# A change to a kernel

A Trainium2 kernel in raw Bass. Each change is traced through the code before it is run; then its result is given, and at the end why.

## The inputs

The reference program's inputs, by name, type and shape:

~~~text
x: float32 [2, 512, 512]
ctx_2048: float32 [2, 1024, 512]
mask_BxS2_bk0: bool [2, 1024]
mask_BxS2_ff1: float32 [2, 1024]
L0_attn_Wq: float32 [512, 512]
L0_attn_Wk: float32 [512, 512]
L0_attn_Wv: float32 [512, 512]
L0_attn_Wo: float32 [512, 512]
L0_ffn_gate_weight: float32 [16, 512]
L0_ffn_e_score_correction_bias: float32 [16]
L0_ffn_gate_proj: float32 [16, 352, 512]
L0_ffn_up_proj: float32 [16, 352, 512]
L0_ffn_down_proj: float32 [16, 512, 352]
L0_ffn_shared_gate_w: float32 [704, 512]
L0_ffn_shared_up_w: float32 [704, 512]
L0_ffn_shared_down_w: float32 [512, 704]
L1_attn_w_in: float32 [3072, 512]
L1_attn_w_out: float32 [512, 2048]
L1_attn_rms_w: float32 [512]
L1_xattn_Wq: float32 [512, 512]
L1_xattn_bq: float32 [512]
L1_xattn_Wk: float32 [512, 512]
L1_xattn_bk: float32 [512]
L1_xattn_Wv: float32 [512, 512]
L1_xattn_bv: float32 [512]
L1_xattn_Wqf: float32 [64, 32]
L1_xattn_Wkf: float32 [64, 32]
L1_xattn_Wo: float32 [512, 512]
L1_xattn_bo: float32 [512]
L1_ffn_w_shared1: float32 [512, 352]
L1_ffn_w_shared2: float32 [352, 512]
L1_ffn_w1: float32 [8, 512, 352]
L1_ffn_w2: float32 [8, 352, 512]
L1_ffn_w_router: float32 [512, 8]
~~~

## The kernel

This version passes the check below. Parts that the changes do not touch are left out, as marked.

~~~python
from contextlib import ExitStack
import concourse.bass as bass
from concourse import mybir
F32 = mybir.dt.float32
F32R = mybir.dt.float32r
BF16 = mybir.dt.bfloat16
I32 = mybir.dt.int32
U8 = mybir.dt.uint8
ALU = mybir.AluOpType
ACT = mybir.ActivationFunctionType
AX = mybir.AxisListType
P = 128
# ... lines 13 to 25 left out
class Signal:
    def __init__(self, sem):
        self.sem, self.value, self.by, self.planned, self.raised = sem, {}, {}, 0, {}
    def plan(self, key, by=1):
        assert key not in self.value, key
        self.planned += by
        self.value[key], self.by[key] = self.planned, by
    def after(self, *key):
        return self.sem, self.value[key]
    def up(self, *key):
        step = 16 if self.by[key] >= 16 else 1
        self.raised[key] = self.raised.get(key, 0) + step
        assert self.raised[key] <= self.by[key], key
        return self.sem, step
class Chain:
    def __init__(self, sem):
        self.sem, self.n = sem, 0
    def up(self):
        self.n += 1
        return self.sem, 1
    def now(self):
        return self.sem, self.n
class Kernel:
    def __init__(self, nc, t, ctx):
        self.nc, self.t, self.ctx = nc, t, ctx
        self.pe, self.act, self.dve, self.pool, self.sp = nc.tensor, nc.scalar, nc.vector, nc.gpsimd, nc.sync
        self.signals = {}
        self.d = Chain(ctx.enter_context(nc.semaphore("dve_chain")))
        self.g = Chain(ctx.enter_context(nc.semaphore("pool_chain")))
        self.bank = [ctx.enter_context(nc.psum_tensor(f"bank{i}", [P, 512], F32)) for i in range(8)]
    def event(self, name, stage=""):
        name = name if name in SHARED or not stage else f"{stage}_{name}"
        if name not in self.signals:
            self.signals[name] = Signal(self.ctx.enter_context(self.nc.semaphore(name)))
        return self.signals[name]
    def constants(self, t):
        e = self.pool
        self.ones, self.earlier = self.sb("ones", [P], BF16), self.sb("earlier", [P], BF16)
        self.upto, self.full, self.number = self.sb("upto", [16, 16]), self.sb("full", [7]), self.sb("number", [64])
        self.s_zeros, self.s_cleared, s_ones = self.event("zeros"), self.event("cleared"), self.event("ones")
        self.s_zeros.plan(())
        tiles = (6 * NTOK + 16 * (P - 1)) // P
        self.clearings = [(at, min(2, tiles - at)) for at in range(0, tiles, 2)]
        self.s_cleared.plan((), 16 * len(self.clearings))
        s_ones.plan(())
        e.memset(self.ones[:, :], 1.0)
        e.memset(self.earlier[:, :], 1.0)
        e.memset(self.upto[:, :, :], 1.0).then_inc(*s_ones.up())
        e.iota(self.full[:, :], pattern=[[P, 7]], base=P, channel_multiplier=0, allow_small_or_imprecise_dtypes=True)
        e.iota(self.number[:, :], pattern=[[1, 64]], base=0, channel_multiplier=0, allow_small_or_imprecise_dtypes=True)
        e.wait_ge(*s_ones.after())
        e.affine_select(out=self.earlier[:, :], in_=self.earlier[:, :], compare_op=ALU.is_ge, fill=0.0, base=-1,
                        pattern=[[1, P]], channel_multiplier=-1)
        e.affine_select(out=self.upto[:, :, :], in_=self.upto[:, :, :], compare_op=ALU.is_ge, fill=0.0, base=0,
                        pattern=[[1, 16], [-1, 16]], channel_multiplier=0).then_inc(*self.g.up())
        self.made = self.g.now()
        self.table = self.nc.dram_tensor("table", [tiles * P, D], F32).ap()
        self.pe_loaded = [self.pe.alloc_register(f"loaded{i}") for i in range(8)]
        self.pe_registers = [[self.pe.alloc_register(f"tile{g}_{i}") for i in range(8)] for g in range(2)]
        self.pool_loaded = [self.pool.alloc_register(f"expert_loaded{i}") for i in range(4)]
        self.sp_loaded = [self.sp.alloc_register(f"need_loaded{i}") for i in range(8)]
        self.sp_registers = [self.sp.alloc_register(f"need{i}") for i in range(8)]
        self.pool_registers = [self.pool.alloc_register(f"expert{i}") for i in range(5)]
    def context_ahead(self, ctxT):
        self.craw = self.sb("m_craw", [KD, SC], scope=self.ahead)
        self.s_context = [self.event(f"c{i}", "m") for i in range(2)]
        for s in self.s_context:
            s.plan((0,), 16)
        self.fetch_context = lambda: [self.sp.dma_start(self.craw[:, 2 * i:2 * i + 2, :], ctxT[0, :, 2 * i:2 * i + 2, :]).then_inc(
            *s.up(0)) for i, s in enumerate(self.s_context)]
    def clear_rows(self, zeros, at, n):
        self.sp.dma_start(self.table[at * P:(at + n) * P, :].rearrange("(n p) d -> p n d", p=P), zeros[:, :].rearrange(
# ... lines 98 to 106 stand in the diff
def product(pe, out, lhs, rhs, first=True, last=True, check=True):
    n = len(lhs)
    for i, ((lh, ll), (rh, rl)) in enumerate(zip(lhs, rhs)):
        for j, (a, b) in enumerate(((lh, rh), (lh, rl), (ll, rh))):
            m = pe.matmul(out, a, b, start=first and i == 0 and j == 0, stop=last and i == n - 1 and j == 2,
                          skip_group_check=not check)
    return m
def low_part(dve, lo, src, hi, scale=None, bias=None):
    hi = hi.bitcast(F32)
    if bias is not None:
        return dve.scalar_tensor_tensor(out=lo, in0=src, scalar=bias, in1=hi, op0=ALU.add, op1=ALU.subtract)
    if scale is not None:
        return dve.scalar_tensor_tensor(out=lo, in0=src, scalar=scale, in1=hi, op0=ALU.mult, op1=ALU.subtract)
    return dve.tensor_tensor(lo, src, hi, ALU.subtract)
class Norm:
    def __init__(self, k, name, sb, y=None, rms=None, banks=None):
        self.k, self.name, self.rms, self.banks = k, name, rms, banks or [i % 4 for i in range(NT)]
        n, self.roots = NT, 1 if rms is None else 2
        self.stats, self.moments, self.var = k.stats, sb("moments", [n]), sb("var", [self.roots * n])
        self.inverse, self.u = sb("inv", [self.roots * n]), sb("u", [self.roots * n])
        self.inv = self.inverse[:, (self.roots - 1) * n:]
        self.y = [sb(f"y{i}", [D])[:, :] for i in range(4)] if y is None else y
        self.slots, self.small_bank = min(n, len(self.y)), 6
        self.s_y, self.s_t, self.s_hi, self.s_lo = (k.event(f"n_{x}") for x in ("y", "t", "hi", "lo"))
        self.s_shift, self.s_x, self.s_w = k.event("shift", "n"), k.event("moved", "n"), k.event("rms", "n")
        for i in range(n):
            for s in (self.s_y, self.s_t, self.s_hi, self.s_lo):
                s.plan((name, i))
        if rms is not None:
            self.w, self.ln, self.shift = sb("w", [KD]), sb("ln", [n]), sb("shift", [n])
            self.s_shift.plan((name,))
            self.s_x.plan((name,))
            self.s_w.plan((name,), 16)
    def sp(self):
        if self.rms is not None:
            self.k.sp.dma_start(self.w[:, :], self.rms).then_inc(*self.s_w.up(self.name))
    def _inverse_root(self, ts):
        e, d = self.k.dve, self.k.d
        each = lambda a: a.rearrange("p (r t) -> p r t", r=self.roots)[:, :, ts]
        v, u, i, inverse = map(each, (self.var[:, :], self.u[:, :], self.small(0, self.roots), self.inverse[:, :]))
        e.tensor_scalar(i.bitcast(I32), v.bitcast(I32), 1, None, ALU.logical_shift_right).then_inc(*d.up())
        e.wait_ge(*d.now())
        e.tensor_scalar(i.bitcast(I32), i.bitcast(I32), -1.0, float(0x5F3759DF), ALU.mult, ALU.add).then_inc(*d.up())
        e.wait_ge(*d.now())
        for n in range(3):
            e.scalar_tensor_tensor(out=u, in0=i, scalar=-0.5, in1=v, op0=ALU.mult, op1=ALU.mult).then_inc(*d.up())
            e.wait_ge(*d.now())
            e.scalar_tensor_tensor(out=u, in0=u, scalar=1.0, in1=i, op0=ALU.mult, op1=ALU.mult).then_inc(*d.up())
            e.wait_ge(*d.now())
            e.scalar_tensor_tensor(out=i if n < 2 else inverse, in0=u, scalar=1.5, in1=i, op0=ALU.add,
                                   op1=ALU.mult).then_inc(*d.up())
            e.wait_ge(*d.now())
    def centre(self, i):
        e, X = self.k.dve, self.k.X
        if i >= self.slots:
            e.wait_ge(*self.s_t.after(self.name, i - self.slots))
        e.tensor_scalar(self.y[i % self.slots], X[:, i, :], self.moments[:, i:i + 1], self.inv[:, i:i + 1],
                        ALU.subtract, ALU.mult).then_inc(*self.s_y.up(self.name, i))
    def small(self, n, of=1):
        return self.k.bank[self.small_bank][:, n * NT:(n + of) * NT]
    def dve_head(self, ts=slice(0, NT)):
        e, d = self.k.dve, self.k.d
        even, odd = self.stats[:, ts, 1:3], self.stats[:, ts, 4:6]
        half, sums, twice, var, dif, mean = (x[:, ts] for x in (*(self.small(n) for n in (2, 3, 4, 5)), self.u[:, 0:NT],
                                                                self.moments[:, :]))
        e.wait_ge(*d.now())
        e.tensor_copy(half, even[:, :, 0]).then_inc(*d.up())
        e.tensor_copy(sums, even[:, :, 1]).then_inc(*d.up())
        e.wait_ge(*d.now())
# ... lines 176 to 211 left out
    def dve(self):
        self.dve_head()
        for i in range(self.slots):
            self.centre(i)
        for i in range(NT):
            self.dve_low(i)
            if i + self.slots < NT:
                self.centre(i + self.slots)
    def dve_half(self):
        self.dve_head()
        for i in range(TT):
            self.centre(i)
        if self.rms is not None:
            self.dve_shift()
            self.k.dve.wait_ge(*self.s_w.after(self.name))
        for i in range(TT):
            self.dve_low(i)
        for i in range(TT, self.slots):
            self.centre(i)
    def dve_parted(self, rest):
        self.dve_head(slice(0, TT))
        for i in range(TT):
            self.centre(i)
        for i in range(TT):
            self.dve_low(i)
        rest()
    def dve_second(self):
        self.small_bank = 7
        self.dve_head(slice(TT, NT))
        for i in range(TT, self.slots):
            self.centre(i)
    def dve_rest(self, i):
        self.dve_low(i)
        if i - TT + self.slots < NT:
            self.centre(i - TT + self.slots)
    def act_tile(self, i):
        e, ts, src = self.k.act, slice(i * P, i * P + P), self._turned(i)
        e.wait_ge(*self.s_t.after(self.name, i))
        if self.rms is None:
            m = e.activation(self.k.YH[:, :, ts], src, ACT.Copy)
        else:
            for c in range(KD):
                m = e.activation(self.k.YH[:, c, ts], src[:, c, :], ACT.Copy, scale=self.w[:, c:c + 1])
        m.then_inc(*self.s_hi.up(self.name, i))
    def act_half(self, meanwhile):
        meanwhile()
        if self.rms is not None:
            self.k.act.wait_ge(*self.s_w.after(self.name))
        for i in range(TT):
            self.act_tile(i)
    def act(self, meanwhile=lambda: None, then=lambda i: None):
        meanwhile()
        for i in range(NT):
            self.act_tile(i)
            then(i)
    def pe_tile(self, i):
        e = self.k.pe
        e.wait_ge(*self.s_y.after(self.name, i))
        if i >= 4:
            e.wait_ge(*self.s_lo.after(self.name, i - 4))
        for c in range(KD):
            m = e.transpose(self.k.bank[self.banks[i]][:, c * P:(c + 1) * P],
                            self.y[i % self.slots][:, c * P:(c + 1) * P], self.k.ident[:, :])
        m.then_inc(*self.s_t.up(self.name, i))
    def dve_mingled(self):
        self.dve_head()
        for i in range(TT):
            self.centre(i)
        for i in range(TT):
            self.dve_low(i)
# ... lines 282 to 288 stand in the diff
                self.k.warm(2)
    def pe_behind(self, i):
        before = [x for x in range(i) if self.banks[x] == self.banks[i]]
        if before:
            self.k.pe.wait_ge(*self.s_lo.after(self.name, before[-1]))
# ... lines 294 to 300 stand in the diff
                then(i - lag)
            self.pe_tile(i)
            self.k.warm(2)
        if then is not None:
            for i in range(NT - lag, NT):
# ... lines 306 to 312 stand in the diff
    def pool_tile(self, i):
        e, X = self.k.pool, self.k.X
        if i == 0:
            e.wait_ge(*self.s_shift.after(self.name))
        e.wait_ge(*self.s_y.after(self.name, i))
        m = e.tensor_scalar(X[:, i, :], X[:, i, :], self.ln[:, i:i + 1], self.shift[:, i:i + 1], ALU.mult, ALU.add)
        if i == NT - 1:
            m.then_inc(*self.s_x.up(self.name))
class Attention:
    SLOTS, SR, TR, OB = 3, 4, 3, 7
    E_AT = [0, 128, 384, 768]
    CHUNKS = [[(3, 0)], [(2, 0), (0, 384)], [(1, 0)]]
    P_AT = [0, 512, 1024, 896]
    TCHUNKS = [[(0, 0)], [(1, 0), (3, 384)], [(2, 0)]]
    P_CHUNK = [(0, 512), (512, 512), (1024, 256)]
    STEPS = 4
    def __init__(self, k, name, w_qkv, w_out, heads, qtiles, hd, rotary=None, rms=None):
        self.k, self.name, self.w_qkv, self.w_out = k, name, w_qkv, w_out
        self.heads, self.qtiles, self.hd, self.rotary = heads, qtiles, hd, rotary
        self.scale = float(hd) ** -0.5
        self.scope = s = ExitStack()
        sb = lambda nm, shape, dt=F32: k.sb(f"{name}_{nm}", shape, dt, s)
        self.kt, self.vt, self.wt = qtiles, qtiles + 1, qtiles + 2
        self.WH, self.WL = sb("WH", [2 * qtiles + 2, KD, P], F32R), sb("WL", [2 * qtiles + 2, KD, P], F32R)
        self.raw = sb("raw", [2, KD, P])
        self.QH, self.QL = sb("QH", [qtiles, NTOK], F32R), sb("QL", [qtiles, NTOK], F32R)
        if rotary is None:
            self.QS, self.KS = sb("QS", [heads, NTOK], F32R), sb("KS", [heads, NTOK], F32R)
        else:
            self.KH, self.KL = sb("KH", [heads, NTOK], F32R), sb("KL", [heads, NTOK], F32R)
            self.cos_sin = sb("cos_sin", [2, T])
        self.VH, self.VL = sb("VH", [heads, NT, P], F32R), sb("VL", [heads, NT, P], F32R)
        self.E = [sb(f"E{i}", [1280]) for i in range(self.SLOTS)]
        PHL = sb("PHL", [4, 1280], F32R)
        self.PH, self.PL = [PHL[:, i, :] for i in range(2)], [PHL[:, 2 + i, :] for i in range(2)]
        self.top, self.total, self.inv = (sb(x, [self.SLOTS, 4]) for x in ("top", "total", "inv"))
        self.f, self.g = ([sb(f"{x}{i}", [T], F32R)[:, :] for i in range(2)] for x in "fg")
        self.causal = sb("causal", [T], BF16)
        if rotary is None:
            self.zeros = sb("zeros", [D])
        self.norm = Norm(k, name, lambda nm, shape: sb(f"n_{nm}", shape),
                         [self.E[i][:, a * D:(a + 1) * D] for i in range(self.SLOTS) for a in range(2)], rms)
        self.head_rows = [(h, slice(h * hd, h * hd + hd)) for h in range(heads)]
        self.queries = [qtiles - 1] + list(range(qtiles - 1))
        self.per_step = [(b, r, h) for b in range(B) for r in self.queries for h in range(heads)]
        self.J = len(self.per_step)
        self.jobs = [(j,) + job for j in range(self.STEPS) for job in self.per_step]
        K, V = self.kt, self.vt
        if rotary is None:
            self.FIRST = [[("P", K, 0)], [("P", 0, 0)], [("P", V, 0)], [("T", 0)]]
            self.FILL = [[("P", K, 1), ("O", 2, -1), ("O", 3, -1)], [("P", 0, 1)], [("P", V, 1)],
                         [("O", 4, -1), ("O", 5, -1), ("T", 1)],
                         [("P", K, 0, 1), ("O", 6, -1), ("O", 7, -1)], [("P", 0, 0, 1)], [("P", V, 0, 1)],
                         [("O", 0), ("O", 1), ("T", 0, 1)]]
            self.SPLIT = {2: (K, 1), 3: (0, 1), 5: (V, 1), 6: (self.wt, 0)}
            self.LEAD = {K: 3, 0: 4, V: 2, self.wt: 2}
            self.NORM = {-2: [4, 5], -1: [6, 7]}
        else:
            self.FIRST = [[("P", K, 0)], [("P", 3, 0)], [("P", V, 0)], [("T", 0), ("P", 0, 0)]]
            self.FILL = [[("P", 1, 0)], [("P", 2, 0)], [("P", K, 1)], [("O", 4, -1), ("O", 5, -1)],
                         [("P", 3, 1)], [("O", 6, -1), ("O", 7, -1)], [("P", V, 1)], [("T", 1), ("P", 0, 1)],
                         [("P", 1, 1)], [("P", 2, 1)], [("P", K, 0, 1)], [("O", 0), ("O", 1)], [("P", 3, 0, 1)],
                         [("O", 2), ("O", 3)], [("P", V, 0, 1)], [("T", 0, 1), ("P", 0, 0, 1)]]
            self.SPLIT = {4: (K, 1), 5: (self.wt, 0), 6: (self.wt + 1, 0), 7: (self.wt + 2, 0), 8: (self.wt + 3, 0),
                          9: (3, 1), 10: (V, 1), 11: (0, 1), 12: (1, 1), 13: (2, 1)}
            self.LEAD = {}
            self.NORM = {m: [NT + m] for m in range(-TT, 0)}
        self.begin, self.M = -len(self.FIRST), len(self.jobs)
        self.VALUES = -2
        self.loops = range(self.begin, self.M + max(n for n, of in enumerate(self.FILL) for x in of if x[-1] == -1) + 1)
        self.plan()
    def fill(self, m):
        if m < 0:
            return [(x[0], 0) + x[1:] for x in self.FIRST[m - self.begin]] if m >= self.begin else []
# ... lines 387 to 395 left out
    def split(self, m):
        if m < self.begin:
            return [(0, self.kt), (0, self.queries[0])]
        if m < 0:
            rest = [self.vt] + list(range(self.qtiles - 1))
            return [(0, rest[m - self.begin])] if m - self.begin < len(rest) else []
# ... lines 402 to 407 left out
    def plan(self):
# ... lines 409 to 422 left out
        for m in [self.begin - 1] + list(self.loops):
            for x in self.split(m):
                self.loads.setdefault(m - (self.LEAD.get(x[1], 1) if m >= 0 else 1), []).append(x)
        self.s_zero.plan((N,))
        if self.rotary is not None:
            self.s_cs.plan((N,), 16)
        self.raw_slot, self.raw_free, split = {}, {}, []
        for m in [self.begin - 1] + list(self.loops):
# ... lines 431 to 436 left out
        self.shared_moves = [x for m in range(self.begin, 0) for x in self.projected(m)] if self.rotary is None else []
        self.slot, self.free, self.fill_bank, self.score_bank = {}, {}, {}, {}
        freed, ring, self.staged = [[], []], 0, {}
        for m in self.loops:
            for ci in range(3):
                if 0 <= m < self.M:
                    self.score_bank[m, ci], ring = ring % self.SR, ring + 1
            for x in self.fill(m):
                if m < 0 and len(self.fill_bank) < 4:
                    self.fill_bank[x] = 4 + len(self.fill_bank)
                else:
                    self.fill_bank[x], ring = ring % self.SR, ring + 1
                if x[0] == "P":
# ... lines 450 to 465 left out
                    if self.rotary is not None:
# ... lines 467 to 472 left out
                elif x[0] == "T":
# ... lines 474 to 492 left out
    def moves(self, j, c, b):
        s, hd, a = self.slot[j, c, b], self.hd, slice(b * T, b * T + T)
        f, g = self.f[s], self.g[s]
        if self.rotary is None:
# ... lines 497 to 507 left out
    def sp(self, entry):
# ... lines 509 to 511 left out
        for x in self.split(self.begin - 1):
            self._load(x)
        if self.rotary is not None:
            e.dma_start(self.cos_sin[:, :, :], self.rotary).then_inc(*self.s_cs.up(N))
        self.norm.sp()
        for x in self.split(self.begin):
            self._load(x)
        e.wait_ge(*self.s_zero.after(N))
        for m in self.loops:
            for x in self.loads.get(m, []):
                self._load(x)
            for x in self.projected(m - 2 if self.rotary is not None else m):
# ... lines 524 to 527 left out
            if self.rotary is not None:
                for x in self.projected(m):
                    self._turn(x)
            elif 2 <= m < 2 + len(self.k.clearings):
# ... lines 532 to 554 left out
    def pool(self, entry):
# ... lines 556 to 558 left out
        if self.rotary is None:
# ... lines 560 to 569 left out
        if self.rotary is not None:
            e.wait_ge(*self.norm.s_y.after(N, TT - 1))
        for x in self.split(self.begin - 1):
            self._pool_weights(*x)
        if self.rotary is not None:
            e.wait_ge(*self.s_cs.after(N))
        for m in self.loops:
            if self.rotary is not None:
# ... lines 578 to 598 left out
    def act(self, entry):
# ... lines 600 to 603 left out
        for m in self.loops:
            for x in self.split(m):
                self._act_weights(*x)
            if 2 <= m < self.M + 2:
                for ci, (at, size) in enumerate(self.P_CHUNK):
                    bank = self.k.bank[self.SR + (3 * (m - 2) + ci) % self.TR]
# ... lines 610 to 621 left out
            if self.rotary is not None and m >= 0:
                self._act_rotated(m - 1)
            self._act_fill(m)
            if self.rotary is not None and m == self.VALUES:
                self._act_rotated(m - 2)
            if m < 0:
# ... lines 628 to 631 left out
                for i in self.NORM.get(m, []):
                    self.norm.act_tile(i)
            if self.rotary is not None and m == self.VALUES:
# ... lines 635 to 647 left out
    def _act_first_weights(self):
        for x in self.split(self.begin - 1):
# ... lines 650 to 657 left out
    def _act_fill(self, m):
        e, N = self.k.act, self.name
        for x in self.fill(m):
# ... lines 661 to 681 left out
            if self.rotary is not None:
# ... lines 683 to 686 left out
    def dve(self, entry, loaded=None):
# ... lines 688 to 695 left out
        if self.rotary is not None:
            e.wait_ge(*self.s_cs.after(N))
        e.wait_ge(*self.s_zero.after(N))
        for m in self.loops:
            if m == self.M and self.rotary is None:
# ... lines 701 to 715 left out
            if self.rotary is not None:
                for x in self.projected(m - 2):
                    s = self.slot[x]
                    e.wait_ge(*self.s_rhi.after(N, *x))
                    low_part(e, self.f[s], self.f[s].bitcast(F32), self.g[s],
                             scale=self.scale if x[1] < self.qtiles else None).then_inc(*self.s_lo.up(N, *x))
                for x in self.projected(m - 1):
                    self._dve_rotate(x)
            if 2 <= m < self.M + 2:
                for ci, (at, size) in enumerate(self.P_CHUNK):
                    bank = self.k.bank[self.SR + (3 * (m - 2) + ci) % self.TR]
                    e.wait_ge(*self.s_phi.after(N, m - 2, ci))
                    low_part(e, self.PL[m % 2][:, at:at + size], bank[:, 0:size],
                             self.PH[m % 2][:, at:at + size]).then_inc(*self.s_plo.up(N, m - 2, ci))
            self._dve_fill(m)
            if m == self.begin + 1 and loaded is not None:
                self.norm.dve_second()
            for i in self.NORM.get(m, []):
                self.norm.dve_rest(i)
            if 3 <= m < self.M + 3 and self.jobs[m - 3][3] == self.heads - 1:
                j, b, r, h = self.jobs[m - 3]
                a = slice(b * T, b * T + T)
                e.wait_ge(*self.s_ohi.after(N, j, r, b))
                low_part(e, self.QL[:, r, a], self.k.bank[self.OB][:, :], self.QH[:, r, a]).then_inc(
                    *self.s_olo.up(N, j, r, b))
    def _stats(self, loaded, tiles):
        for i in tiles:
            if i % 2 == 0:
                self.k.dve.wait_ge(*loaded[i // 2])
            self.k.row_stats(i)
    def _dve_rotate(self, x):
        e, N, s = self.k.dve, self.name, self.slot[x]
        f, g = self.f[s].bitcast(F32), self.g[s].bitcast(F32)
        e.wait_ge(*self.s_turn[s].after(N, *x))
        e.tensor_tensor(f, f, self.cos_sin[:, 0, :], ALU.mult).then_inc(*self.s_p1.up(N, *x))
        e.wait_ge(*self.s_p1.after(N, *x))
        e.wait_ge(*self.s_p2.after(N, *x))
        e.tensor_tensor(f, f, g, ALU.add).then_inc(*self.s_p3.up(N, *x))
    def _dve_fill(self, m):
        e, N, X = self.k.dve, self.name, self.k.X
        for x in self.fill(m):
            bank = self.k.bank[self.fill_bank[x]]
            if x[0] == "P":
                _, j, c, b = x
                if c == self.vt or self.rotary is not None:
                    continue
                s = self.slot[x[1:]]
                e.wait_ge(*self.s_hi.after(N, j, c, b))
                low_part(e, self.f[s], bank[:, :], self.g[s], scale=self.scale if c < self.qtiles else None).then_inc(
                    *self.s_lo.up(N, j, c, b))
            elif x[0] == "T":
                _, j, b = x
                src, bs = bank[:, :].rearrange("p (i c) -> p i c", i=TT), slice(b * TT, b * TT + TT)
                e.wait_ge(*self.s_vhi.after(N, j, b))
                for h, cs in self.head_rows:
                    i = low_part(e, self.VL[:, h, bs, cs], src[:, :, cs], self.VH[:, h, bs, cs], scale=1.0)
                i.then_inc(*self.s_vlo.up(N, j, b))
            else:
                _, j, g = x
                e.wait_ge(*self.s_out.after(N, j, g))
                if j:
                    e.wait_ge(*self.s_x.after(N, j - 1, g))
                elif g == 0 and self.norm.rms is not None:
                    e.wait_ge(*self.norm.s_x.after(N))
                e.tensor_tensor(X[:, g, :], bank[:, :], X[:, g, :], ALU.add).then_inc(*self.s_x.up(N, j, g))
                if j == self.STEPS - 1:
                    e.wait_ge(*self.s_x.after(N, j, g))
                    self.k.row_stats(g)
    def pe(self, entry):
        e, N = self.k.pe, self.name
        if entry is not None:
# ... lines 787 to 797 stand in the diff
                self._pe_fill(m, emptied)
            for i in self.NORM.get(m, []):
                self.norm.pe_tile(i)
                emptied[i % 4] = self.norm.s_lo.after(N, i)
            if 3 <= m < self.M + 3:
                self._pe_values(m - 3, emptied)
    def _pe_fill(self, m, emptied):
        e, N, Q = self.k.pe, self.name, self.qtiles
        y = lambda kk, a: (self.k.YH[:, kk, a], self.k.YL[:, kk, a])
        for x in self.fill(m):
            bk = self.fill_bank[x]
            bank = self.k.bank[bk]
            if x[0] == "P":
                _, j, c, b = x
                e.wait_ge(*self.s_wlo.after(N, j, c))
                if j == 0:
                    e.wait_ge(*self.norm.s_lo.after(N, b * TT + TT - 1))
                if bk in emptied:
                    e.wait_ge(*emptied[bk])
                product(e, bank[:, :], [(self.WH[:, c, kk, :], self.WL[:, c, kk, :]) for kk in range(KD)],
                        [y(kk, slice(b * T, b * T + T)) for kk in range(KD)]).then_inc(*self.s_proj.up(N, j, c, b))
                emptied[bk] = (self.s_vev.after(N, j, b) if c == self.vt else
                               self.s_hi.after(N, j, c, b) if self.rotary is not None else self.s_lo.after(N, j, c, b))
            elif x[0] == "T":
                _, j, b = x
                staged = self.staged[j, b]
                e.wait_ge(*self.s_vev.after(N, j, b))
                if bk in emptied:
                    e.wait_ge(*emptied[bk])
                for i in range(TT):
                    t = e.transpose(bank[:, i * P:(i + 1) * P], staged[:, i * P:(i + 1) * P], self.k.ident[:, :])
                t.then_inc(*self.s_vt.up(N, j, b))
                emptied[bk] = self.s_vlo.after(N, j, b)
            else:
                _, j, g = x
                if bk in emptied:
                    e.wait_ge(*emptied[bk])
                if g == 0:
                    e.wait_ge(*self.s_wlo.after(N, j, self.wt + Q - 1))
                if g % TT == 0:
                    e.wait_ge(*self.s_olo.after(N, j, self.queries[-1], g // TT))
                a = slice(g * P, g * P + P)
                product(e, bank[:, :], [(self.QH[:, r, a], self.QL[:, r, a]) for r in range(Q)],
                        [(self.out_weights(self.WH, r), self.out_weights(self.WL, r)) for r in range(Q)]).then_inc(
                    *self.s_out.up(N, j, g))
                emptied[bk] = self.s_x.after(N, j, g)
    def _pe_scores(self, m, emptied):
        e, N = self.k.pe, self.name
        j, b, r, h = self.jobs[m]
        if h % (self.heads // 2) == 0:
            part = h // (self.heads // 2)
            e.wait_ge(*self.s_stack[self.slot[j, r, b]][part].after(N, j, r, b))
            if r == self.queries[0]:
                e.wait_ge(*self.s_stack[self.slot[j, self.kt, b]][part].after(N, j, self.kt, b))
        for ci, chunk in enumerate(self.CHUNKS):
            bk = self.score_bank[m, ci]
            bank = self.k.bank[bk]
            if bk in emptied:
                e.wait_ge(*emptied[bk])
            for i, off in chunk:
                w = P * (i + 1)
                qs, ks = slice(b * T + i * P, b * T + i * P + P), slice(b * T, b * T + w)
                if self.rotary is None:
                    t = e.matmul(bank[:, off:off + w], self.QS[0:96, h, qs], self.KS[0:96, h, ks], start=True, stop=True)
                else:
                    for x, keys in enumerate((self.KH, self.KL)):
                        t = e.matmul(bank[:, off:off + w], (self.QH, self.QL)[h][:, r, qs], keys[:, h, ks],
                                     start=x == 0, stop=x == 1)
            t.then_inc(*self.s_s.up(N, m, ci))
            emptied[bk] = self.s_mx.after(N, m, chunk[-1][0])
    def _pe_transposes(self, m, emptied):
        e, N, sl = self.k.pe, self.name, m % self.SLOTS
        for ci, chunk in enumerate(self.TCHUNKS):
            bk = self.SR + (3 * m + ci) % self.TR
# ... lines 872 to 906 left out
class Memory:
# ... lines 908 to 955 left out
    def sp(self, entry):
        e = self.k.sp
        e.wait_ge(*entry)
        for b in range(B):
            e.dma_start(self.ma[:, b, :], self.mask[b].rearrange("(a n) -> a n", a=1).broadcast_to([P, SC])).then_inc(
# ... lines 961 to 1047 left out
    def dve(self, entry):
# ... lines 1049 to 1059 left out
        for n in range(NT + 2):
# ... lines 1061 to 1064 left out
            elif n < NT:
# ... lines 1066 to 1118 left out
        emptied = {}
# ... lines 1120 to 1144 left out
        emptied[bk] = self.s_x.after(i)
# ... lines 1146 to 1180 left out
class Mixture:
    XB, OB, UB, DB = 3, 2, 3, 3
    READ = 16
# ... lines 1184 to 1324 left out
    def sp(self, entry):
# ... lines 1326 to 1328 left out
        if self.bias is not None:
            e.dma_start(self.bs[:, :], self.bias.rearrange("(a n) -> a n", a=1).broadcast_to([P, self.R])).then_inc(
# ... lines 1331 to 1347 left out
    def _landed(self, i):
# ... lines 1349 to 1351 left out
        elif i < self.READ:
# ... lines 1353 to 1359 left out
        elif i == self.READ:
# ... lines 1361 to 1510 left out
        e, N, bank = self.k.act, self.name, self.k.bank
# ... lines 1512 to 1568 left out
        e, N, X, bank = self.k.dve, self.name, self.k.X, self.k.bank
# ... lines 1570 to 1667 left out
    def _largest(self, v, above):
        e, d, R, top = self.k.dve, self.k.d, self.R, self.top
        best, nth, both = self.banked(0, 384, [NT, 8]), self.banked(7, 256, [NT, R]), self.banked(7, 384, [NT, R])
        of, equal = self.scratched("of", "early", [NT]), self.scratched("equal", "early", [NT, R])
        each = lambda a: a.rearrange("p (t a) -> p t a", a=1).broadcast_to([P, NT, R])
# ... lines 1673 to 1676 left out
        least = best[:, :, top - 1:top].broadcast_to([P, NT, R])
# ... lines 1678 to 1695 left out
    def _route(self):
# ... lines 1697 to 1700 left out
        each = lambda a: a.rearrange("p (t a) -> p t a", a=1).broadcast_to([P, NT, R])
# ... lines 1702 to 1709 left out
        if self.bias is not None:
# ... lines 1711 to 1720 left out
            for to in (cb, ch):
                e.tensor_tensor(to, sc, bs.rearrange("p (a r) -> p a r", a=1).broadcast_to([P, NT, R]),
# ... lines 1723 to 1738 left out
            e.tensor_tensor(gt, c4, gf.rearrange("p (n a) -> p n a", a=1).broadcast_to([P, NT * G, S_]),
# ... lines 1740 to 1779 left out
        end, before, place = late("end", [R]), early("before", [R]), late("place", [NT, R])
# ... lines 1781 to 1783 left out
        e.tensor_tensor(more, count.rearrange("p (r a) -> p r a", a=1).broadcast_to([P, R, 7]),
                        self.k.full[:, :].rearrange("p (a x) -> p a x", a=1).broadcast_to([P, R, 7]),
# ... lines 1786 to 1791 left out
        e.scalar_tensor_tensor(out=below, in0=tiles.rearrange("p (a r) -> p a r", a=1).broadcast_to([P, R, R]),
# ... lines 1793 to 1802 left out
        e.scalar_tensor_tensor(out=place, in0=before.rearrange("p (a r) -> p a r", a=1).broadcast_to([P, NT, R]),
# ... lines 1804 to 1851 left out
    def _tables(self, end, ones, count):
# ... lines 1853 to 1861 left out
        for a in range(0, NR, 4 * NT):
# ... lines 1863 to 1865 left out
            e.tensor_tensor(past[0:1, 0:n, :], self.k.number[0:1, a:a + n].rearrange("p (s a) -> p s a", a=1).broadcast_to([1, n, R]),
                            end[0:1, :].rearrange("p (a r) -> p a r", a=1).broadcast_to([1, n, R]), ALU.is_ge).then_inc(*d.up())
# ... lines 1868 to 1879 left out
        e, N, bank = self.k.pe, self.name, self.k.bank
        e.wait_ge(*entry)
        self.norm.pe_mingled()
        emptied = {r: self.norm.s_lo.after(N, i) for i, r in enumerate(self.norm.banks)}
# ... lines 1884 to 1920 left out
        emptied[0] = self.s_xlo.after(N, i)
# ... lines 1922 to 1928 left out
        emptied[bk] = self.s_turned.after(N, b)
# ... lines 1930 to 1940 left out
    def _pe_places(self, emptied):
# ... lines 1942 to 1947 left out
        for i in range(NT):
            e.matmul(out[:, (i + 1) * R:], self.k.ones[:, :], self.chosen[:, i:i + 1, :].broadcast_to([P, NT - i, R]),
                     start=False, stop=False, skip_group_check=True)
        e.matmul(out, self.k.ones[:, :], self.chosen[:, NT:, :].broadcast_to([P, NT + 1, R]), start=False, stop=True).then_inc(*self.s_pos.up(N))
        emptied[0] = self.s_place.after(N)
# ... lines 1953 to 1972 left out
        e, N, bank = self.k.pe, self.name, self.k.bank
# ... lines 1974 to 2007 left out
        emptied[bk] = self.s_ev.after(N, n)
# ... lines 2009 to 2013 left out
class Linear:
# ... lines 2015 to 2118 left out
    def _everywhere(self, to, of):
        return self.k.sp.dma_start(to[:, :], self.t[of].rearrange("(a n) -> a n", a=1).broadcast_to([P, D]))
# ... lines 2121 to 2202 left out
    def act(self, entry):
        e, bank = self.k.act, self.k.bank
# ... lines 2205 to 2236 left out
        for b in range(B):
            for c in range(KD + 1):
# ... lines 2239 to 2252 left out
                elif b == 0 and c == 3:
# ... lines 2254 to 2284 left out
    def dve(self, entry):
        e, d, bank, X = self.k.dve, self.k.d, self.k.bank, self.k.X
# ... lines 2287 to 2323 left out
        for b in range(B):
            for c in range(KD + 1):
# ... lines 2326 to 2337 left out
                elif b == 0 and c == KD:
# ... lines 2339 to 2359 left out
        e, bank = self.k.dve, self.k.bank
        before = (b, i - 1) if i else (b - 1, CT - 1)
        e.wait_ge(*self.s_vp.after(b, i))
        if b or i:
            e.wait_ge(*self.s_vlo.after(*before))
        e.tensor_tensor(self.v[:, :, 0:self.HD], bank[4][:, :].rearrange("p (h e) -> p h e", e=self.HD),
                        self.bv[:, :].rearrange("p (h e) -> p h e", e=self.HD), ALU.add).then_inc(*self.s_v.up(b, i))
        for c in range(2):
            e.wait_ge(*self.s_f.after(b, i, c))
            if b or i:
                e.wait_ge(*self.s_kflo.after(*before, c))
            e.tensor_scalar(self.kf[:, c * 512:c * 512 + 512], bank[(2 * i + c) % 4][:, :], 0.0, self.am[:, i:i + 1],
                            ALU.max, ALU.mult).then_inc(*self.s_kf.up(b, i, c))
        e.wait_ge(*self.s_vhi.after(b, i))
        low_part(e, self.vHL[i % 2][:, 1, :, :], self.v[:, :, :], self.vHL[i % 2][:, 0, :, :]).then_inc(
            *self.s_vlo.up(b, i))
        for c in range(2):
            fs = slice(c * 512, c * 512 + 512)
            e.wait_ge(*self.s_kfhi.after(b, i, c))
            low_part(e, self.kfL[i % 2][:, fs], self.kf[:, fs], self.kfH[i % 2][:, fs]).then_inc(
                *self.s_kflo.up(b, i, c))
    def _divide(self, b, i):
        e, d, HD, VA = self.k.dve, self.k.d, self.HD, self.VA
        for c in range(2):
            nu = self.k.bank[4 + (2 * i + c) % 4][:, 0:8 * VA].rearrange("p (h e) -> p h e", e=VA)
            dh = self.den[:, i % 2, 8 * c:8 * c + 8]
            e.wait_ge(*self.s_read.after(b, i, c))
            e.tensor_scalar(dh, nu[:, :, HD], 1e-8, None, ALU.add).then_inc(*d.up())
            e.wait_ge(*d.now())
            e.reciprocal(dh, dh).then_inc(*d.up())
            e.wait_ge(*d.now())
            if c == 0 and (b or i >= 2):
                e.wait_ge(*(self.s_ot.after(b, i - 2) if i >= 2 else self.s_ot.after(b - 1, TT - 2 + i)))
            e.tensor_tensor(self.o[i % 2][:, 8 * c * HD:8 * (c + 1) * HD].rearrange("p (h e) -> p h e", e=HD),
                            nu[:, :, 0:HD], dh.rearrange("p (h a) -> p h a", a=1).broadcast_to([P, 8, HD]),
                            ALU.mult).then_inc(*self.s_o.up(b, i, c))
    def pe(self, entry):
        e, bank = self.k.pe, self.k.bank
        e.wait_ge(*entry)
        emptied = {}
        for b in range(B):
            for i in range(CT):
                if i % 4 == 0:
                    self._pe_keys(b, i // 4, emptied)
                self._pe_values_and_features(b, i, emptied)
                if i >= 1:
                    self._pe_contract(b, i - 1, emptied)
                if b == 0:
                    r = self.norm.banks[i]
                    e.wait_ge(*emptied[r])
                    self.norm.pe_tile(i)
                    emptied[r] = self.norm.s_lo.after("lin", i)
            self._pe_contract(b, CT - 1, emptied)
        e.wait_ge(*self.s_wlo_dve.after("q", KD - 2))
        e.wait_ge(*self.s_wlo_pool.after("q", KD - 1))
        e.wait_ge(*self.norm.s_lo.after("lin", NT - 1))
        for b in range(B):
            for c in range(KD + 1):
                if c < KD:
                    self._pe_query(b, c, emptied)
                if c >= 1:
                    self._pe_features(b, c - 1, emptied)
            for i in range(TT + 2):
                if i < TT:
                    self._pe_readout(b, i, emptied)
                if 1 <= i <= TT:
                    self._pe_transposes(b, i - 1, emptied)
                if i >= 2:
                    self._pe_project(b, i - 2, emptied)
    def _pe_keys(self, b, h, emptied):
        e, hs = self.k.pe, slice(h * 512, h * 512 + 512)
# ... lines 2431 to 2436 stand in the diff
                e.wait_ge(*emptied[c])
            for kk in range(KD):
                if b == 0 and h == 0 and c == 0:
                    e.wait_ge(*self.s_clo_dve.after(0, 0, kk))
                m = product(e, self.k.bank[c][:, :], [self.weights("k", kk, slice(c * P, c * P + P))],
                            [(self.CH[:, kk, hs], self.CL[:, kk, hs])], first=kk == 0, last=kk == KD - 1)
            m.then_inc(*self.s_k.up(b, h, c))
            emptied[c] = self.s_klo.after(b, h, c)
    def _pe_values_and_features(self, b, i, emptied):
        e, bank = self.k.pe, self.k.bank
        a, ka = slice(i * P, i * P + P), slice(i % 4 * P, i % 4 * P + P)
        if b == 0 and i == 0:
            e.wait_ge(*self.s_wlo_dve.after("v", KD - 1))
        if 4 in emptied:
            e.wait_ge(*emptied[4])
        product(e, bank[4][:, :], [(self.CH[:, kk, a], self.CL[:, kk, a]) for kk in range(KD)],
                [self.weights("v", kk, slice(0, D)) for kk in range(KD)]).then_inc(*self.s_vp.up(b, i))
        emptied[4] = self.s_v.after(b, i)
        for c in range(2):
            r = (2 * i + c) % 4
            e.wait_ge(*emptied[r])
            for d in range(2):
                if b == 0 and i == 0 and c == 0 and d == 0:
                    e.wait_ge(*self.s_flo.after("q"))
                if i % 4 == 0:
                    e.wait_ge(*self.s_klo.after(b, i // 4, 2 * c + d))
                m = product(e, bank[r][:, d * 256:(d + 1) * 256],
                            [(self.KH[:, 2 * c + d, ka], self.KL[:, 2 * c + d, ka])],
                            [(self.F["k"][0][:, :], self.F["k"][1][:, :])])
            m.then_inc(*self.s_f.up(b, i, c))
            emptied[r] = self.s_kf.after(b, i, c)
    def _pe_contract(self, b, i, emptied):
        e, bank, VA = self.k.pe, self.k.bank, self.VA
        e.wait_ge(*self.s_vlo.after(b, i))
        e.wait_ge(*self.s_kflo.after(b, i, 1))
        for r, ps in self.PAIRS.items():
            n = len(ps) * 4 * VA
            if i == 0:
                if r in emptied:
                    e.wait_ge(*emptied[r])
                e.matmul(bank[r][:, 0:n], self.k.identb[:, :], self.zerob[:, 0:n], start=True, stop=False)
            for d, p in enumerate(ps):
                fs, at = slice(p * P, p * P + P), d * 4 * VA
                both = self.vHL[i % 2][:, :, 2 * p:2 * p + 2, :].rearrange("p x h e -> p x (h e)")
                e.matmul(bank[r][:, at:at + 4 * VA], self.kfH[i % 2][:, fs], both, start=False, stop=False,
                         skip_group_check=True)
                m = e.matmul(bank[r][:, at:at + 2 * VA], self.kfL[i % 2][:, fs], both[:, 0, :], start=False, stop=False,
                             skip_group_check=True)
            if i == CT - 1:
                e.matmul(bank[r][:, 0:n], self.k.identb[:, :], self.zerob[:, 0:n], start=False, stop=True).then_inc(
                    *self.s_sum.up(b, r))
                emptied[r] = self.s_acc.after(b, r)
        m.then_inc(*self.s_c.up(b, i))
    def _pe_query(self, b, c, emptied):
        e, r = self.k.pe, c % 2
        e.wait_ge(*emptied[r])
        product(e, self.k.bank[r][:, :], [self.weights("q", kk, slice(c * P, c * P + P)) for kk in range(KD)],
                [(self.k.YH[:, kk, b * T:b * T + T], self.k.YL[:, kk, b * T:b * T + T])
                 for kk in range(KD)]).then_inc(*self.s_q.up(b, c))
        emptied[r] = self.s_qlo.after(b, c)
    def _pe_features(self, b, c, emptied):
        e = self.k.pe
        e.wait_ge(*self.s_qlo.after(b, c))
        for d in range(2):
            p = 2 * c + d
            r, fs = 2 + p % 2, slice(d * P, (d + 1) * P)
            e.wait_ge(*emptied[r])
            product(e, self.k.bank[r][:, :], [(self.F["q"][0][:, fs], self.F["q"][1][:, fs])],
                    [(self.KH[:, c, :], self.KL[:, c, :])]).then_inc(*self.s_qf.up(b, p))
            emptied[r] = self.s_qflo.after(b, p)
# ... lines 2507 to 2528 left out
        emptied[r] = self.s_olo.after(b, i)
# ... lines 2530 to 2538 left out
        emptied[r] = self.s_x.after(b, i)
# ... lines 2540 to 2545 left out
def program(nc, t):
    with ExitStack() as ctx:
# ... lines 2548 to 2550 left out
        k.ident, k.identb = k.sb("ident", [P]), k.sb("identb", [P], BF16)
        s_in = [k.event(f"x_in{i}") for i in range(4)]
        s_zero, s_ident, s_identb, s_end = (k.event(x) for x in ("zeroed", "ident", "identb", "stored"))
# ... lines 2554 to 2568 left out
        k.dve.tensor_copy(k.identb[:, :], k.ident[:, :]).then_inc(*s_identb.up())
# ... lines 2570 to 2574 left out
        stages = (
# ... lines 2576 to 2579 left out
                lambda: Attention(k, "a1", t["a1_qkv"], t["a1_wo"], heads=2, qtiles=4, hd=64, rotary=t["rotary"],
# ... lines 2581 to 2602 left out
def _laid_out(i):
# ... lines 2604 to 2630 left out
    a["rotary"] = np.stack([np.tile(co, (4, 1)), np.concatenate([-si, si, -si, si])], axis=1)
# ... lines 2632 to 2665 left out
~~~

## The check

Each version is built for the chip and then run in the instruction-level simulator with its race detector on. The run must end, and the outputs must be finite and agree with the reference within bounds. A version can fail by a data race, a semaphore race, a deadlock, NaN or inf, wrong values, a read of memory that it has not written, or a refusal by the build. The simulator fills memory that was never written with NaN and refuses most reads of bytes that still belong to an earlier tile.

## Change 1, to the kernel above

~~~diff
--- before.py
+++ after.py
@@ -98,9 +98,9 @@
             "p (a d) -> p a d", a=1).broadcast_to([P, n, D])).then_inc(*self.s_cleared.up())
     def row_stats(self, i):
         self.dve.bn_stats(self.stats[:, i, :], self.X[:, i, :]).then_inc(*self.d.up())
-    def warm(self, n):
+    def warm(self, n, bank=7):
         for _ in range(n):
-            self.pe.matmul(self.bank[7][:, :], self.identb[:, :], self.identb[:, :].rearrange("p (a c) -> p a c", a=1).broadcast_to(
+            self.pe.matmul(self.bank[bank][:, :], self.identb[:, :], self.identb[:, :].rearrange("p (a c) -> p a c", a=1).broadcast_to(
                 [P, KD, P]), start=True, stop=True)
     def sb(self, name, shape, dt=F32, scope=None):
         return (scope or self.ctx).enter_context(self.nc.sbuf_tensor(name, [P] + list(shape), dt))
@@ -282,7 +282,7 @@
         for i in range(TT, NT):
             self.centre(i)
     def pe_mingled(self):
-        self.k.warm(9)
+        self.k.warm(19)
         for i in range(TT):
             self.pe_tile(i)
             if i < TT - 1:
@@ -294,7 +294,7 @@
         self.pe_tile(i)
     def pe(self, then=None):
         e, lag = self.k.pe, 2
-        self.k.warm(9)
+        self.k.warm(22)
         for i in range(NT):
             if then is not None and i >= lag:
                 e.wait_ge(*self.s_lo.after(self.name, i - lag))
@@ -306,7 +306,7 @@
                 e.wait_ge(*self.s_lo.after(self.name, i))
                 then(i)
     def pe_half(self):
-        self.k.warm(9)
+        self.k.warm(24)
         for i in range(TT):
             self.pe_tile(i)
             self.k.warm(2)
@@ -787,11 +787,16 @@
             e.wait_ge(*entry)
         emptied = {}
         self.norm.pe_half()
+        idle = {self.begin: 6, 0: 18, 1: 5, 2: 4, 3: 7} if self.rotary is not None else {}
         for m in self.loops:
+            if m <= 0:
+                self.k.warm(idle.get(m, 0))
             if m == 0 and self.rotary is not None:
                 self._pe_fill(m, emptied)
             if 0 <= m < self.M:
                 self._pe_scores(m, emptied)
+            if m > 0:
+                self.k.warm(idle.get(m, 0))
             if 2 <= m < self.M + 2:
                 self._pe_transposes(m - 2, emptied)
             if m or self.rotary is None:
@@ -2431,6 +2436,9 @@
         if b == 0 and h == 0:
             e.wait_ge(*self.s_wlo_pool.after("k", KD - 1))
         else:
+            if b and h == 0:
+                e.wait_ge(*emptied[0])
+                self.k.warm(9, 0)
             self._context_split(e, b, h)
         for c in range(KD):
             if c in emptied:
~~~

### Trace

1. The hunks in order.
- `warm` gains a `bank=7` parameter. It issues n full-bank matmuls (`start=True, stop=True`) into that bank, reading `identb`.
- `pe_mingled`: warm count 9 to 19, bank 7.
- `Norm.pe`: 9 to 22, bank 7.
- `pe_half`: 9 to 24, bank 7.
- `Attention.pe`: a dictionary `idle`, non-empty only with rotary. It puts 6 matmuls at m = begin and 18 at m = 0, both ahead of the fill. At m = 1, 2, 3 it puts 5, 4 and 7 after the scores. All go to bank 7 and carry no wait.
- `Linear._pe_keys`: for b = 1, h = 0, a wait on `emptied[0]` followed by 9 matmuls into bank 0.

2. Legality of the new matmuls. The moving operand is `identb` broadcast to [P, KD, P]. The default call keeps its earlier shape, and `self.bank[bank][:, :]` is 512 fp32, exactly one 2 KiB bank. No allocation is added.

3. Larger counts in the three Norm methods. Each enlarges a run that already stood at that point on the PE queue, with the same bank and the same neighbours. Norm scratch is `small_bank = 6`, except in `dve_second`, which switches to bank 7. Do the longer runs reach that DVE scratch? `dve_second` runs at m = begin+1 when `loaded is not None`. With rotary, NORM is {-4:[4], -3:[5], -2:[6], -1:[7]}, so DVE would do `dve_rest(4)` at m = -4. That would wait on a tile which `dve_second` centres only at m = -3. The passing code could not do this, so `loaded` belongs to the non-rotary stage, where `idle` is {}. In that stage the last warm of `pe_half` precedes the K projection on the PE queue. The Trainium skill's "TensorE: Matmul & The Clock Gate" page says matmuls start and complete in program order. DVE's `_dve_fill(begin)` waits on `s_hi` for that projection before it reaches `dve_second`, so the count does not matter there.

4. Which fills use bank 7 in the rotary stage? FIRST has four entries, so begin = -4. `plan` runs `if m < 0 and len(self.fill_bank) < 4: self.fill_bank[x] = 4 + len(self.fill_bank)`:
- m = -4: ("P",0,K,0) gets bank 4.
- m = -3: ("P",0,3,0) gets bank 5.
- m = -2: ("P",0,V,0) gets bank 6.
- m = -1: ("T",0,0) gets bank 7. ("P",0,0,0) then takes the ring, with ring = 0, so bank 0.
Bank 7 is later also OB, used by `_pe_values` from m = 3.

5. m = begin, warm(6). The last writer of bank 7 is the warm in `pe_half`, on the same queue. The first fill into bank 7 comes at m = -1, later on that queue. No reader of bank 7 exists between them in the printed rotary code, and norm scratch stays in bank 6. This insertion closes.

6. m = -1 on PE, in order. `_pe_fill` takes ("T",0,0): it waits on `s_vev`, then on `emptied[7]` only if that key exists, which it does not yet. Four transposes into `bank[:, i * P:(i + 1) * P]` of bank 7 follow, then `t.then_inc(*self.s_vt.up(N, j, b))` and `emptied[bk] = self.s_vlo.after(N, j, b)`. The reader visible here is DVE in `_dve_fill(-1)`: `src = bank[:, :].rearrange(...)`. It waits on `s_vhi` and then calls `low_part(e, self.VL[...], src[:, :, cs], ...)` for each head, with the last one incrementing `s_vlo`. The high part VH comes from ACT in omitted lines. Bank 7 therefore stays live from the transposes until `s_vlo(0,0)`.

7. What PE waits on between those transposes and the warm at m = 0:
- ("P",0,0,0): `s_wlo(0,0)`, for a weight tile split at m = -3 (rest = [V,0,1,2], m - begin = 1).
- the same item: `norm.s_lo(3)`.
- the same item: `emptied[0]`, which is `norm.s_lo(4)`, set when norm tile 4 was turned at m = -4.
- `norm.pe_tile(7)`: `s_y(7)`. There are six y slots, so `centre(7)` follows `dve_low(5)` in `dve_rest(5)` at m = -3, unless it ran still earlier.
- the same tile: `s_lo(3)`.
Could one of these be reached only after `s_vlo(0,0)`? The DVE ones belong to iterations no later than -3, whereas `s_vlo(0,0)` is incremented in `_dve_fill(-1)`. The code producing `s_wlo` is partly omitted, but it is work for the split at m = -3 and has no printed dependency on bank 7. None of these waits closes the question.

8. m = 0. The new code is `if m <= 0: self.k.warm(idle.get(m, 0))`, which is 18 matmuls into bank 7. `warm` has no wait and never consults `emptied[7]`. It stands before `_pe_fill(0)` and before `_pe_scores(0)`, so waits in those calls come too late. After the transposes raise `s_vt`, PE may run the bank-0 projection and tile 7, then start writing bank 7 with identity products while ACT and DVE still read the transposed V. Program order on PE covers the write after the transposes. It orders nothing against readers on other engines.

9. Is the distance in time a protection? No semaphore expresses it. The DVE low pass also sits behind `s_vhi` and rotations on its own queue, so it can be late. The "PSUM — Partial Sum Buffer" page of the Trainium skill adds that TensorE writing while ScalarE or VectorE reads one bank and quadrant is a collision error, not something arbitrated. Here all four quadrants and all 512 columns are shared.

10. m = 1, 2, 3. These warms fall before the first use of OB at m = 3 (`_pe_values(0)`, issued after warm(7)), and the fills from ring use banks 0 to 3. They share only the same unguarded V(0,0) readers. Rotary scores at m = 0 need VH for nothing, so no added ordering is visible there either. They add nothing met earlier.

11. `_pe_keys` at b = 1, h = 0. `emptied[0]` is waited on before `warm(9, 0)`, and the key exists from batch 0. The c = 0 loop then waits on the same value again and writes with `first=kk == 0`, which restarts the bank. Same-queue order covers warm before product, so this one is guarded.

12. Weighing. Every other insertion except the warms at m = 1, 2 and 3 is ordered by a queue or by `emptied[0]`. The 18 matmuls at m = 0 overwrite bank 7 with no order against the ACT and DVE reads of the transposed values of job 0, batch 0. A race detector should meet this before any value comparison. Wrong V values would be a consequence only on some schedules. The forecast is a data race on PSUM bank 7.

Verdict before the run: it fails with a data race (chance of passing: 5 in 100).

### Result

The version failed with a data race.

~~~text
PsumBankConflict: PSUM bank conflict (core 0): Activation READ(bank7) and the earlier PE WRITE(bank7) both use PSUM bank 7, partitions 0-31, and nothing orders them: the earlier instruction is PE instruction #5175 and engine Activation is only synchronized with PE instructions through #5141.
Prior Instruction I-22088 :  PE Matmult out=[dt.float32@bank7_set:[[512, 128], [1, 512]]] in=[dt.bfloat16@identb_set:[[128, 128], [0, 4], [1, 128]], dt.bfloat16@identb_set:[[128, 128], [1, 128]]] start_tensor_calc=True stop_tensor_calc=True tile_size=(128, 128) tile_position=(0, 0) 
Current Instruction I-19125 : ACT Activation wait:S[vt]>=9 out=[dt.float32r@a1_VH_set:[[2048, 128], [128, 4], [1, 64]]] in=[dt.float32@bank7_set:[[512, 128], [128, 4], [1, 64]], 0, 1, 0] func=ActivationFunctionType.Copy 
~~~

## Trying a fix

Step 8 found it. ACT's `a1_VH` copy reads the transposed values in `bank7`. From the last transpose, PE #5141, 12 projection matmuls, 4 transposes of norm tile 7 and `warm(18)` reach #5175. The warm must first wait on `emptied[7]`, that is `s_vlo(0,0)`.

~~~diff
--- before.py
+++ after.py
@@ -791,4 +791,6 @@
         for m in self.loops:
             if m <= 0:
+                if m in idle and self.OB in emptied:
+                    e.wait_ge(*emptied[self.OB])
                 self.k.warm(idle.get(m, 0))
             if m == 0 and self.rotary is not None:
~~~

`s_vlo(0,0)` follows the DVE reads, and they follow `s_vhi` from ACT, so one wait orders both readers before the 18 matmuls and the later warms. At `begin` the key is absent. The new risk is a deadlock, but the consumers of iteration -1 appear to need only PE work already issued. A second conflict in another stage could have been hidden; the bank 0 warm is guarded, so this weighs little. Chance of passing: 88 in 100.

The patched version passed the check.

The run confirms that waiting on `emptied[self.OB]` removes the conflict; the patched version was not run on a chip. This is a cure: all 18 warms stay in `bank7`. It gives up their overlap with the V copy and low pass, and the fill and scores of m = 0 queue behind the same wait. That ACT raises `s_vhi` rests on left-out lines.

## Why change 1 failed

The rule is in the code: `_pe_fill` and `_pe_scores` rewrite a bank that has an `emptied` entry only after waiting on it, and for bank 7 that entry was `self.s_vlo.after(N, j, b)`. In the passing kernel nothing rewrote bank 7 between those transposes and their readers without such a wait.

A chip can be harmed too, if the accesses meet. The PSUM page gives `PSUM_COLLISION` and wrong read data when TensorE writes and ScalarE reads one bank and quadrant together, and a warm that lands first replaces V.

The trace in hindsight. The forecast of a data race on PSUM bank 7 was right. Steps 6 to 8 decided it. Step 10 is false where it calls the V(0,0) readers unguarded at m = 1, 2 and 3 and sees no added ordering at m = 0. The third score chunk of m = 0 uses bank 3, so `_pe_scores(0)` waits on `emptied[3]`, which norm tile 7 set to `norm.s_lo(7)` at m = -1. DVE does `dve_rest(7)` after `_dve_fill(-1)`, which waits on `s_vhi` and raises `s_vlo(0,0)`, so the later warms come behind both readers even without the repair; only the warm at m = 0, which stands before that wait, was unordered. The verdict does not rest on step 10. The ACT reader in step 6 and the producer of `s_wlo` in step 7 lay in left-out lines; the message confirms the ACT read. The DVE half of the race, and the warms at m = 1, 2, 3 alone, are not run. The patched version keeps the six warms at `self.begin` on bank 7 and the guarded bank-0 warms in `_pe_keys` as the change wrote them, so the closures in steps 5 and 11 hold in the simulator.

To carry over. When filler matmuls are added to a kernel that tracks `emptied` per bank, find the last producer of the filler's bank at each insertion point, and check that the first filler is ordered after that bank's readers, by a wait on its `emptied` entry or by another wait that already covers them.
